# A change to a kernel

A Trainium2 kernel in Tile for eight cores. Each change is traced through the code before it is run; then its result is given, and at the end why.

## The reference

~~~python
import numpy as np
import jax
import jax.numpy as jnp
def _softmax(x, axis=-1):
    return jax.nn.softmax(x, axis=axis)
def _gelu(x):
    return jax.nn.gelu(x, approximate=True)
def _silu(x):
    return jax.nn.silu(x)
def _sigmoid(x):
    return jax.nn.sigmoid(x)
def _layernorm(x, axis=-1, eps=1e-05):
    m = jnp.mean(x, axis=axis, keepdims=True)
    v = jnp.var(x, axis=axis, keepdims=True)
    return (x - m) / jnp.sqrt(v + eps)
def _scatter_add(tgt, idx, src, axis=0):
    return tgt.at[idx].add(src)
def _segment_sum(src, seg, n):
    return jax.ops.segment_sum(src, seg, n)
kernel_name = 'mk_recurrent_d1_jaxref_r8_281d79'
def setup_float32(seed: int=0):
    np.random.seed(seed)
    _w = jnp.asarray
    def _L0_attn_setup():
        import math
        import jax, jax.numpy as jnp
        import numpy as np
        E = 128
        H = 16
        DH = E // H
        R = 8
        ALPHA = 16
        LORA_S = ALPHA / R
        def build_slopes(h):
            start = 2 ** (-2 ** (-(math.log2(h) - 3)))
            return jnp.asarray([start * start ** i for i in range(h)], dtype=jnp.float32)
        def _lora(x, W, A, Bm):
            return x @ W.T + x @ Bm.T @ A.T * LORA_S
        key = jax.random.key(0)
        ks = jax.random.split(key, 12)
        B, T = (2, 256)
        x = jax.random.normal(ks[0], (B, T, E), dtype=jnp.float32)
        def lin(k):
            return jax.random.normal(k, (E, E), dtype=jnp.float32) / math.sqrt(E)
        inp = {'x': x, 'Wq': lin(ks[1]), 'Aq': jax.random.normal(ks[2], (E, R)) * 0.01, 'Bq': jax.random.normal(ks[3], (R, E)) * 0.01, 'Wk': lin(ks[4]), 'Ak': jax.random.normal(ks[5], (E, R)) * 0.01, 'Bk': jax.random.normal(ks[6], (R, E)) * 0.01, 'Wv': lin(ks[7]), 'Av': jax.random.normal(ks[8], (E, R)) * 0.01, 'Bv': jax.random.normal(ks[9], (R, E)) * 0.01, 'Wp': lin(ks[10])}
        return inp
    _L0_attn_in = _L0_attn_setup()
    def _L0_ffn_setup():
        import jax, jax.numpy as jnp
        import numpy as np
        E, D, H = (8, 128, 512)
        B, S = (4, 512)
        TEMPERATURE = 1.0
        key = jax.random.key(0)
        ks = jax.random.split(key, 7)
        sc = 0.02
        return {'x': jax.random.normal(ks[0], (B, S, D), dtype=jnp.float32), 'W1': jax.random.normal(ks[1], (E, D, H), dtype=jnp.float32) * sc, 'b1': jax.random.normal(ks[2], (E, H), dtype=jnp.float32) * sc, 'W2': jax.random.normal(ks[3], (E, H, D), dtype=jnp.float32) * sc, 'b2': jax.random.normal(ks[4], (E, D), dtype=jnp.float32) * sc, 'Wr': jax.random.normal(ks[5], (D, E), dtype=jnp.float32) * sc, 'br': jax.random.normal(ks[6], (E,), dtype=jnp.float32) * sc}
    _L0_ffn_in = _L0_ffn_setup()
    _d = {'L0_attn_x': _L0_attn_in['x'], 'L0_attn_Wq': _L0_attn_in['Wq'], 'L0_attn_Aq': _L0_attn_in['Aq'], 'L0_attn_Bq': _L0_attn_in['Bq'], 'L0_attn_Wk': _L0_attn_in['Wk'], 'L0_attn_Ak': _L0_attn_in['Ak'], 'L0_attn_Bk': _L0_attn_in['Bk'], 'L0_attn_Wv': _L0_attn_in['Wv'], 'L0_attn_Av': _L0_attn_in['Av'], 'L0_attn_Bv': _L0_attn_in['Bv'], 'L0_attn_Wp': _L0_attn_in['Wp'], 'L0_ffn_W1': _L0_ffn_in['W1'], 'L0_ffn_b1': _L0_ffn_in['b1'], 'L0_ffn_W2': _L0_ffn_in['W2'], 'L0_ffn_b2': _L0_ffn_in['b2'], 'L0_ffn_Wr': _L0_ffn_in['Wr'], 'L0_ffn_br': _L0_ffn_in['br']}
    _x0 = _d['L0_attn_x']
    _d['L0_attn_x'] = jax.random.normal(jax.random.fold_in(jax.random.key(0), 1), (16, 256, 128), dtype=_x0.dtype)
    del _x0
    return _d
def reference_float32(L0_attn_x, L0_attn_Wq, L0_attn_Aq, L0_attn_Bq, L0_attn_Wk, L0_attn_Ak, L0_attn_Bk, L0_attn_Wv, L0_attn_Av, L0_attn_Bv, L0_attn_Wp, L0_ffn_W1, L0_ffn_b1, L0_ffn_W2, L0_ffn_b2, L0_ffn_Wr, L0_ffn_br):
    def _L0_attn_ref(x, Wq, Aq, Bq, Wk, Ak, Bk, Wv, Av, Bv, Wp):
        import math
        import jax, jax.numpy as jnp
        import numpy as np
        E = 128
        H = 16
        DH = E // H
        R = 8
        ALPHA = 16
        LORA_S = ALPHA / R
        def build_slopes(h):
            start = 2 ** (-2 ** (-(math.log2(h) - 3)))
            return jnp.asarray([start * start ** i for i in range(h)], dtype=jnp.float32)
        def _lora(x, W, A, Bm):
            return x @ W.T + x @ Bm.T @ A.T * LORA_S
        B, T, _ = x.shape
        slopes = build_slopes(H)
        q = _lora(x, Wq, Aq, Bq).reshape(B, T, H, DH).transpose(0, 2, 1, 3)
        k = _lora(x, Wk, Ak, Bk).reshape(B, T, H, DH).transpose(0, 2, 1, 3)
        v = _lora(x, Wv, Av, Bv).reshape(B, T, H, DH).transpose(0, 2, 1, 3)
        s = jnp.einsum('bhqd,bhkd->bhqk', q, k) / math.sqrt(DH)
        i = jnp.arange(T, dtype=jnp.float32)[:, None]
        j = jnp.arange(T, dtype=jnp.float32)[None, :]
        alibi = slopes[:, None, None] * (i - j)
        mask = jnp.triu(jnp.full((T, T), -jnp.inf, dtype=jnp.float32), 1)
        s = s + alibi[None] + mask
        p = jax.nn.softmax(s, axis=-1)
        o = jnp.einsum('bhqk,bhkd->bhqd', p, v).transpose(0, 2, 1, 3).reshape(B, T, E)
        return o @ Wp.T
    def _L0_ffn_ref(x, W1, b1, W2, b2, Wr, br):
        import jax, jax.numpy as jnp
        import numpy as np
        E, D, H = (8, 128, 512)
        B, S = (4, 512)
        TEMPERATURE = 1.0
        routing_logits = (x @ Wr + br) / TEMPERATURE
        routing_probs = jax.nn.softmax(routing_logits, axis=-1)
        indices = jnp.argmax(routing_probs, axis=-1)
        out = jnp.zeros_like(x)
        num_experts = W1.shape[0]
        for i in range(num_experts):
            mask = (indices == i).astype(x.dtype)[..., None]
            xi = x * mask
            h = jax.nn.relu(xi @ W1[i] + b1[i])
            out = out + (h @ W2[i] + b2[i])
        return out
    x = L0_attn_x
    xn = _layernorm(x, axis=-1)
    s = _L0_attn_ref(xn, L0_attn_Wq, L0_attn_Aq, L0_attn_Bq, L0_attn_Wk, L0_attn_Ak, L0_attn_Bk, L0_attn_Wv, L0_attn_Av, L0_attn_Bv, L0_attn_Wp)
    g = _silu(_L0_ffn_ref(xn, L0_ffn_W1, L0_ffn_b1, L0_ffn_W2, L0_ffn_b2, L0_ffn_Wr, L0_ffn_br))
    x = x + s * g
    return x
_drawn_inputs = setup_float32
def setup_float32(seed=0):
    import zlib
    import numpy as np
    out = dict(_drawn_inputs(seed))
    spreads = {}
    factors = {'L0_attn_Wq': 4.934,
     'L0_attn_Aq': 8.0,
     'L0_attn_Bq': 8.0,
     'L0_attn_Wk': 4.923,
     'L0_attn_Ak': 8.0,
     'L0_attn_Bk': 8.0,
     'L0_attn_Wv': 3.215,
     'L0_attn_Av': 8.0,
     'L0_attn_Bv': 8.0,
     'L0_attn_Wp': 3.233,
     'L0_ffn_W1': 5.006,
     'L0_ffn_b1': 8.0,
     'L0_ffn_W2': 4.081,
     'L0_ffn_b2': 5.131,
     'L0_ffn_Wr': 4.564,
     'L0_ffn_br': 8.0}
    for name, (base, spread) in spreads.items():
        noise = np.random.default_rng([zlib.crc32(name.encode()), seed]).standard_normal(out[name].shape)
        drawn = base * np.exp(spread * noise) if base else spread * noise
        out[name] = jnp.asarray(drawn.astype(out[name].dtype))
    for name, factor in factors.items():
        out[name] = (out[name] * factor).astype(out[name].dtype)
    return out
def setup_inputs():
    return {k: jnp.asarray(v).astype(jnp.bfloat16) for k, v in setup_float32(0).items()}
def reference(**inputs):
    out = reference_float32(**{k: v.astype(jnp.float32) for k, v in inputs.items()})
    return jax.tree.map(lambda v: v.astype(jnp.bfloat16), out)
~~~

## The kernel

This version passes the check below. Lines that stand in the diff are not repeated here, as marked.

~~~python
import numpy as np
import ml_dtypes
import concourse.bass as bass
import concourse.tile as tile
# ... lines 5 to 25 stand in the diff
    psel = np.zeros((128, 512))
    for g in range(4):
        for r in range(4):
            for d in range(8):
# ... lines 30 to 59 stand in the diff
        tc.psum_pool(name="pa", bufs=2) as pa,
        tc.psum_pool(name="pf", bufs=2) as pf,
        tc.psum_pool(name="py", bufs=1) as py,
        tc.psum_pool(name="pm", bufs=1) as pm,
# ... lines 64 to 178 stand in the diff
        nc.tensor.matmul(prl[:, 4], ones[:], wr[:], start=True, stop=True)
# ... lines 180 to 199 stand in the diff
        for c in range(4):
            nc.tensor.matmul(
                pidx[:, c // 2, c % 2], _bc(idx[:, c : c + 1], 1, 128), ident, start=True, stop=True
            )
        idxb = s.tile([128, 2, 256], BF, name="idxb")
# ... lines 205 to 352 stand in the diff
                            inc += bin(get_dma_mask_from_physical(ph, phys0)).count("1")
                        cc.wait_entry_barrier(synchronizes=[every[:]])
                        cc.wait_inc(cc.sems[b], inc, acquire=[every[:]])
                    else:
# ... lines 357 to 363 stand in the diff
                            routing_id=pa0.rid,
                            dma_engine_mask=get_dma_mask_from_physical(me, phys0),
                        )
        nc.sync.dma_start(out=orow[:, 0:2], in_=res[:].rearrange("p b c d -> p b (c d)"))
        ev = every[:].rearrange("p r b f -> p (r b) f")
        nc.sync.dma_start(out=orow[:, 2:9], in_=ev[:, 0:7])
        nc.scalar.dma_start(out=orow[:, 9:16], in_=ev[:, 7:14])
~~~

## The check

Each version is built for the chip and then run in the instruction-level simulator with its race detector on. The run must end, and the outputs must be finite and agree with the reference within bounds. A version can fail by a data race, a semaphore race, a deadlock, NaN or inf, wrong values, a read of memory that it has not written, or a refusal by the build. The simulator fills memory that was never written with NaN and refuses most reads of bytes that still belong to an earlier tile. Tile gives a tile its slot at its first write; tiles of one tag take their slots in the order in which the code first writes them, while other ready work may be reordered; a deadlock over slots is found when the kernel is built.

## Change 1, to the kernel above

~~~diff
--- before.py
+++ after.py
@@ -5,21 +5,20 @@
 from concourse import mybir
 from concourse.libnrt import PhysicalAddress, get_dma_mask_from_physical, logical_to_physical_core_id
 BF = mybir.dt.bfloat16
+F16 = mybir.dt.float16
 F32 = mybir.dt.float32
-FR = mybir.dt.float32r
 ACTF = mybir.ActivationFunctionType
 OP = mybir.AluOpType
 AX = mybir.AxisListType
 NEG = -1.0e30
+MROW = 11
+MSC = 64.0
 def input_shard_spec():
     return {"L0_attn_x": (("core_a", "core_b", "hbm"), None, None)}
 def _bc(ap, axis, n):
     shape = list(ap.shape)
     shape[axis] = n
     return ap.broadcast_to(shape)
-def _round_bits(v, bits):
-    m, e = np.frexp(v)
-    return np.ldexp(np.round(m * 2.0**bits) / 2.0**bits, e)
 def _consts():
     ident = np.eye(128)
     mask = np.where(np.arange(128)[None, :] > np.arange(128)[:, None], NEG, 0.0)
@@ -30,30 +29,29 @@
                 psel[(4 * g + r) * 8 + d, g * 128 + 32 * r + d] = 1.0
     jt = np.zeros((128, 256))
     for p in range(128):
-        if p % 32 in (8, 9):
+        if p % 32 in (8, 9, 10):
             jt[p] = np.arange(256)
-    sel = np.zeros((128, 8))
-    for p in range(128):
-        if p % 32 < 8:
-            sel[p, p % 32] = 1.0
-    cb = np.concatenate([ident, mask, psel, jt, sel, mask.T], axis=1).astype(ml_dtypes.bfloat16)
+        if p % 32 == MROW:
+            jt[p] = MSC
     start = 2.0 ** (-(2.0 ** (-(4 - 3))))
     slopes = [np.float32(start * start**i) for i in range(16)]
     al = np.zeros((128, 4), np.float32)
     for g in range(4):
         for r in range(4):
-            s = float(slopes[4 * g + r])
-            hi = _round_bits(s, 11)
-            al[32 * r + 8, g] = -hi
-            al[32 * r + 9, g] = -(s - hi)
-    return cb, al
+            s = np.float32(slopes[4 * g + r])
+            for k in range(3):
+                part = np.float32(s.astype(ml_dtypes.bfloat16))
+                al[32 * r + 8 + k, g] = -part
+                s = np.float32(s - part)
+    rank = np.tile(8.0 - np.arange(8), (128, 1))
+    return np.concatenate([ident, mask, mask, mask.T, mask.T, psel, jt, al, rank], axis=1).astype(ml_dtypes.bfloat16)
 def kernel(tc, ins, outs):
     nc = tc.nc
     x_d = ins["L0_attn_x"]
     out = outs[0]
-    cb_np, al_np = _consts()
+    cb_np = _consts()
     cb_d = nc.inline_tensor(cb_np, name="cb")
-    al_d = nc.inline_tensor(al_np, name="al")
+    NCB = cb_np.shape[1]
     with (
         tc.sbuf_pool(name="s", bufs=1) as s,
         tc.sbuf_pool(name="w", bufs=2) as w,
@@ -64,115 +62,124 @@
     ):
         x = s.tile([128, 2, 2, 128], BF, name="x")
         nc.sync.dma_start(out=x[:], in_=x_d[:, :, :].rearrange("b (p c) d -> p b c d", c=2))
-        cb = s.tile([128, 1160], BF, name="cb")
+        cb = s.tile([128, NCB], BF, name="cb")
         nc.scalar.dma_start(out=cb[:], in_=cb_d[:, :])
-        wq = {}
-        eng = {"q": nc.sync, "k": nc.scalar, "v": nc.sync, "p": nc.scalar}
-        for n in "qkvp":
-            wq[n] = s.tile([128, 128], BF, name="w" + n)
-            eng[n].dma_start(out=wq[n][:], in_=ins["L0_attn_W" + n][:, :])
-        la, lb = {}, {}
-        for n in "qkv":
-            la[n] = s.tile([128, 8], BF, name="la" + n)
-            nc.gpsimd.dma_start(out=la[n][:], in_=ins["L0_attn_A" + n][:, :])
-            lb[n] = s.tile([8, 128], BF, name="lb" + n)
-            nc.gpsimd.dma_start(out=lb[n][:], in_=ins["L0_attn_B" + n][:, :])
-        al = s.tile([128, 4], F32, name="al")
-        nc.gpsimd.dma_start(out=al[:], in_=al_d[:, :])
+        la = s.tile([128, 3, 32], BF, name="la")
+        nc.vector.memset(la[:], 0.0)
+        wqkv = s.tile([128, 3, 128], BF, name="wqkv")
+        wp = s.tile([128, 128], BF, name="wp")
+        lb = s.tile([128, 128], BF, name="lb")
+        aeng = [nc.sync, nc.scalar, nc.gpsimd]
+        beng = [nc.sync, nc.scalar, nc.gpsimd]
+        for i, n in enumerate("qkv"):
+            aeng[i].dma_start(out=la[:, i, 0:8], in_=ins["L0_attn_A" + n][:, :])
+            beng[i].dma_start(out=lb[32 * i : 32 * i + 8, :], in_=ins["L0_attn_B" + n][:, :])
+            (nc.sync, nc.scalar, nc.sync)[i].dma_start(out=wqkv[:, i], in_=ins["L0_attn_W" + n][:, :])
         wr = s.tile([128, 8], BF, name="wr")
         nc.gpsimd.dma_start(out=wr[:], in_=ins["L0_ffn_Wr"][:, :])
         br = s.tile([128, 8], BF, name="br")
         nc.gpsimd.dma_start(out=br[:], in_=_bc(ins["L0_ffn_br"][:].unsqueeze(0), 0, 128))
         b1 = s.tile([8, 512], BF, name="b1")
-        nc.gpsimd.dma_start(out=b1[:], in_=ins["L0_ffn_b1"][:, :])
+        nc.sync.dma_start(out=b1[:], in_=ins["L0_ffn_b1"][:, :])
         b2 = s.tile([8, 128], BF, name="b2")
-        nc.gpsimd.dma_start(out=b2[:], in_=ins["L0_ffn_b2"][:, :])
+        nc.scalar.dma_start(out=b2[:], in_=ins["L0_ffn_b2"][:, :])
         w1 = s.tile([128, 8, 512], BF, name="w1")
         w2 = s.tile([128, 8, 4, 128], BF, name="w2")
         for h in range(2):
             es = slice(4 * h, 4 * h + 4)
             nc.sync.dma_start(out=w1[:, es], in_=ins["L0_ffn_W1"][es].rearrange("e d h -> d e h"))
             nc.sync.dma_start(out=w2[:, es], in_=ins["L0_ffn_W2"][es].rearrange("e (p c) d -> p e c d", c=4))
+        nc.sync.dma_start(out=wp[:], in_=ins["L0_attn_Wp"][:, :])
         ident = cb[:, 0:128]
-        maskb = cb[:, 128:256]
-        psel = cb[:, 256:768]
-        jt = cb[:, 768:1024]
-        sel = cb[:, 1024:1032]
-        maskbT = cb[:, 1032:1160]
-        every = s.tile([128, 7, 2, 256], BF, name="every")
-        nc.gpsimd.memset(every[:], 0.0)
-        ones = s.tile([128, 128], BF, name="ones")
-        nc.gpsimd.memset(ones[:], 1.0)
-        identr = s.tile([128, 128], FR, name="identr")
-        nc.vector.tensor_copy(identr[:], ident)
+        mask2 = cb[:, 128:384].rearrange("p (n c) -> p n c", c=128)
+        maskT2 = cb[:, 384:640].rearrange("p (n c) -> p n c", c=128)
+        psel = cb[:, 640:1152]
+        jt = cb[:, 1152:1408]
+        alb = cb[:, 1408:1412]
+        rank = cb[:, 1412:1420]
+        tiny = s.tile([128, 4], F32, name="tiny")
+        mhalf = s.tile([128, 4], F32, name="mhalf")
+        wz = s.tile([128, 512], BF, name="wz")
+        nc.vector.memset(tiny[:], 1.0)
+        nc.vector.memset(wz[:], 0.0)
+        nc.gpsimd.memset(mhalf[:], -0.5)
+        tiny2 = s.tile([128, 4], F32, name="tiny2")
+        nc.gpsimd.tensor_tensor(tiny2[:], tiny[:], mhalf[:], OP.pow)
+        tiny3 = s.tile([128, 4], F32, name="tiny3")
+        nc.scalar.activation(tiny3[:], tiny[:], ACTF.Exp)
+        pz = py.tile([128, 512], F32, name="pz", tag="y")
+        for _ in range(8):
+            nc.tensor.matmul(pz[:], wz[:, 0:128], wz[:], start=True, stop=True)
+        al = s.tile([128, 4], F32, name="al")
+        nc.vector.tensor_copy(al[:], alb)
         st = s.tile([128, 4, 6], F32, name="st")
         mv = s.tile([128, 4, 2], F32, name="mv")
         rstd = s.tile([128, 4], F32, name="rstd")
-        xn = s.tile([128, 4, 128], FR, name="xn")
+        xn = s.tile([128, 4, 128], F16, name="xn")
         xc = x[:].rearrange("p b c d -> p (b c) d")
         for c in range(4):
             nc.vector.bn_stats(st[:, c], xc[:, c])
         for c in range(4):
             nc.vector.bn_aggr(mv[:, c], st[:, c])
         ve = s.tile([128, 4], F32, name="ve")
-        mhalf = s.tile([128, 4], F32, name="mhalf")
-        nc.gpsimd.memset(mhalf[:], -0.5)
         nc.vector.tensor_scalar(ve[:], mv[:, :, 1], 1e-5, None, OP.add)
         nc.gpsimd.tensor_tensor(rstd[:], ve[:], mhalf[:], OP.pow)
         for c in range(4):
             nc.vector.tensor_scalar(xn[:, c], xc[:, c], mv[:, c, 0:1], rstd[:, c : c + 1], OP.subtract, OP.mult)
         xT = s.tile([128, 4, 128], BF, name="xT")
-        pt = pm.tile([128, 4, 128], BF, name="pt", tag="m")
+        pt = pf.tile([128, 4, 128], BF, name="pt", tag="f")
         for c in range(4):
             nc.tensor.transpose(pt[:, c], xc[:, c], ident)
         nc.scalar.copy(xT[:], pt[:])
-        xnT = s.tile([128, 2, 256], FR, name="xnT")
-        xnTb = s.tile([128, 2, 256], BF, name="xnTb")
-        pt = pm.tile([128, 2, 2, 128], F32, name="pt", tag="m")
-        for c in range(4):
-            nc.tensor.matmul(pt[:, c // 2, c % 2], xn[:, c], identr[:], start=True, stop=True)
-        for b in range(2):
-            nc.scalar.copy(xnT[:, b].rearrange("d (p c) -> d p c", c=2), pt[:, b].rearrange("d c p -> d p c"))
-        nc.vector.tensor_copy(xnTb[:], xnT[:])
-        wT = {}
-        for n in "qkv":
-            cols = 128 if n == "v" else 512
-            rhs = ident if n == "v" else psel
-            ps = pf.tile([8, 512], F32, name="pla", tag="f")
-            nc.tensor.matmul(ps[:, :cols], la[n][:], rhs, start=True, stop=True)
-            lat = w.tile([8, 512], BF, name="lat")
-            nc.vector.tensor_scalar(lat[:, :cols], ps[:, :cols], 2.0, None, OP.mult)
-            ps = pf.tile([128, 512], F32, name="pw", tag="f")
-            nc.tensor.matmul(ps[:, :cols], wq[n][:], rhs, start=True, stop=False)
-            nc.tensor.matmul(ps[:, :cols], lb[n][:], lat[:, :cols], start=False, stop=True)
-            wT[n] = s.tile([128, cols], FR, name="wT" + n)
-            nc.scalar.activation(wT[n][:], ps[:, :cols], ACTF.Copy, scale=(1.0 / np.sqrt(8.0) if n == "q" else 1.0))
-        wpT = s.tile([128, 128], BF, name="wpT")
-        ps = pf.tile([128, 128], BF, name="pwp", tag="f")
-        nc.tensor.transpose(ps[:], wq["p"][:], ident)
-        nc.vector.tensor_scalar(wpT[:], ps[:], 0.5, None, OP.mult)
+        aT = s.tile([96, 128], BF, name="aT")
+        ps = pf.tile([96, 128], BF, name="paT", tag="f")
+        nc.tensor.transpose(ps[:], la[:].rearrange("p n r -> p (n r)"), ident)
+        nc.scalar.activation(aT[:], ps[:], ACTF.Copy, scale=2.0)
+        pab = pa.tile([128, 2, 512], F32, name="pab", tag="a")
+        pav = pm.tile([128, 128], F32, name="pav", tag="m")
+        for i in range(3):
+            dst = pab[:, i, 0:128] if i < 2 else pav[:]
+            nc.tensor.matmul(dst, aT[32 * i : 32 * i + 8, :], lb[32 * i : 32 * i + 8, :], start=True, stop=True)
+        we = s.tile([128, 3, 128], F16, name="we")
+        nc.vector.tensor_tensor(we[:, 0:2], pab[:, :, 0:128], wqkv[:, 0:2], OP.add)
+        nc.vector.tensor_tensor(we[:, 2], pav[:], wqkv[:, 2], OP.add)
+        xnT = s.tile([128, 2, 256], F16, name="xnT")
+        ptn = pm.tile([128, 2, 2, 128], F32, name="ptn", tag="m")
+        for c in range(4):
+            nc.tensor.matmul(ptn[:, c // 2, c % 2], xn[:, c], ident, start=True, stop=True)
+        pw = pa.tile([128, 2, 512], F32, name="pw", tag="a")
+        nc.tensor.matmul(pw[:, 0], we[:, 0], psel, start=True, stop=True)
+        nc.tensor.matmul(pw[:, 1], we[:, 1], psel, start=True, stop=True)
+        pwv = pf.tile([128, 128], F32, name="pwv", tag="f")
+        nc.tensor.matmul(pwv[:], we[:, 2], ident, start=True, stop=True)
+        wqT = s.tile([128, 512], F16, name="wqT")
+        wkT = s.tile([128, 512], F16, name="wkT")
+        wvT = s.tile([128, 128], F16, name="wvT")
+        nc.scalar.activation(wqT[:], pw[:, 0], ACTF.Copy, scale=1.0 / np.sqrt(8.0))
+        nc.scalar.copy(wkT[:], pw[:, 1])
+        nc.scalar.copy(wvT[:], pwv[:])
+        nc.scalar.copy(xnT[:, 0].rearrange("d (p c) -> d p c", c=2), ptn[:, 0].rearrange("d c p -> d p c"))
+        nc.vector.tensor_copy(xnT[:, 1].rearrange("d (p c) -> d p c", c=2), ptn[:, 1].rearrange("d c p -> d p c"))
         xnT2 = xnT[:].rearrange("d b t -> d (b t)")
         qT, kT = [], []
         for g in range(4):
-            ps = pf.tile([128, 512], F32, name="pq", tag="f")
-            nc.tensor.matmul(ps[:], wT["q"][:, g * 128 : g * 128 + 128], xnT2, start=True, stop=True)
-            qg = s.tile([128, 2, 256], FR, name=f"qT{g}")
-            nc.scalar.activation(qg[:].rearrange("p b t -> p (b t)"), ps[:], ACTF.Identity, bias=al[:, g : g + 1])
+            ps = pa.tile([128, 2, 512], F32, name="pqk", tag="a")
+            nc.tensor.matmul(ps[:, 0], wqT[:, g * 128 : g * 128 + 128], xnT2, start=True, stop=True)
+            nc.tensor.matmul(ps[:, 1], wkT[:, g * 128 : g * 128 + 128], xnT2, start=True, stop=True)
+            qg = s.tile([128, 2, 256], F16, name=f"qT{g}")
+            nc.scalar.activation(qg[:].rearrange("p b t -> p (b t)"), ps[:, 0], ACTF.Identity, bias=al[:, g : g + 1])
+            kg = s.tile([128, 2, 256], F16, name=f"kT{g}")
+            nc.vector.tensor_tensor(
+                kg[:], ps[:, 1].rearrange("p (b t) -> p b t", b=2), _bc(jt.unsqueeze(1), 1, 2), OP.add
+            )
             qT.append(qg)
-            ps = pf.tile([128, 512], F32, name="pk", tag="f")
-            nc.tensor.matmul(ps[:], wT["k"][:, g * 128 : g * 128 + 128], xnT2, start=True, stop=True)
-            kg = s.tile([128, 2, 256], FR, name=f"kT{g}")
-            nc.vector.tensor_tensor(
-                kg[:], ps[:].rearrange("p (b t) -> p b t", b=2), _bc(jt.unsqueeze(1), 1, 2), OP.add
-            )
             kT.append(kg)
-        v1 = s.tile([128, 4, 16, 9], BF, name="v1")
-        nc.gpsimd.memset(v1[:], 1.0)
-        ps = pm.tile([128, 4, 128], F32, name="pv", tag="m")
-        for c in range(4):
-            nc.tensor.matmul(ps[:, c], xnT2[:, c * 128 : c * 128 + 128], wT["v"][:], start=True, stop=True)
-        for c in range(4):
-            nc.scalar.copy(v1[:, c, :, 0:8], ps[:, c].rearrange("p (h d) -> p h d", d=8))
+        ones = s.tile([128, 128], BF, name="ones")
+        nc.gpsimd.memset(ones[:], 1.0)
+        nm = [s.tile([128, 2, 4, 32], BF, name=f"nm{b}") for b in range(2)]
+        mT = [s.tile([128, 2, 128], F16, name=f"mT{i}") for i in range(4)]
+        for b in range(2):
+            nc.gpsimd.memset(nm[b][:], 0.0)
         prl = pm.tile([128, 5, 8], F32, name="prl", tag="m")
         for c in range(4):
             nc.tensor.matmul(prl[:, c], xT[:, c], wr[:], start=True, stop=True)
@@ -180,20 +187,15 @@
         lg = s.tile([128, 5, 8], F32, name="lg")
         nc.vector.tensor_copy(lg[:], prl[:])
         lgc = s.tile([128, 4, 8], F32, name="lgc")
-        for c in range(4):
-            nc.vector.scalar_tensor_tensor(lgc[:, c], lg[:, 4], mv[:, c, 0:1], lg[:, c], OP.mult, OP.subtract)
-        nrs = s.tile([128, 4], F32, name="nrs")
-        nc.vector.tensor_scalar(nrs[:], rstd[:], -1.0, None, OP.mult)
-        for c in range(4):
-            nc.vector.scalar_tensor_tensor(lgc[:, c], lgc[:, c], nrs[:, c : c + 1], br[:], OP.mult, OP.add)
+        nc.vector.tensor_tensor(lgc[:], _bc(mv[:, :, 0:1], 2, 8), _bc(lg[:, 4:5], 1, 4), OP.mult)
+        nc.vector.tensor_tensor(lgc[:], lg[:, 0:4], lgc[:], OP.subtract)
+        nc.vector.tensor_tensor(lgc[:], lgc[:], _bc(rstd[:].unsqueeze(2), 2, 8), OP.mult)
+        nc.vector.tensor_tensor(lgc[:], lgc[:], _bc(br[:].unsqueeze(1), 1, 4), OP.add)
         lmx = s.tile([128, 4], F32, name="lmx")
         nc.vector.tensor_reduce(lmx[:], lgc[:], axis=AX.X, op=OP.max)
         eqm = s.tile([128, 4, 8], F32, name="eqm")
         nc.vector.tensor_tensor(eqm[:], lgc[:], _bc(lmx[:].unsqueeze(2), 2, 8), OP.is_equal)
-        rank = s.tile([128, 8], F32, name="rank")
-        for e in range(8):
-            nc.gpsimd.memset(rank[:, e : e + 1], float(8 - e))
-        nc.vector.tensor_tensor(eqm[:], eqm[:], _bc(rank[:].unsqueeze(1), 1, 4), OP.mult)
+        nc.vector.tensor_tensor(eqm[:], eqm[:], _bc(rank.unsqueeze(1), 1, 4), OP.mult)
         idx = s.tile([128, 4], BF, name="idx")
         nc.vector.tensor_reduce(idx[:], eqm[:], axis=AX.X, op=OP.max)
         pidx = pm.tile([128, 2, 2, 128], F32, name="pidx", tag="m")
@@ -205,148 +207,193 @@
         for b in range(2):
             nc.scalar.copy(idxb[:, b].rearrange("d (p c) -> d p c", c=2), pidx[:, b].rearrange("d c p -> d p c"))
         b1T = s.tile([128, 4, 8], F32, name="b1T")
-        ps = pm.tile([128, 4, 8], F32, name="pb1", tag="m")
-        b1v = b1[:].rearrange("e (p c) -> e p c", c=4)
-        for c in range(4):
-            nc.tensor.matmul(ps[:, c], b1v[:, :, c], ident[0:8, 0:8], start=True, stop=True)
-        nc.vector.tensor_copy(b1T[:], ps[:])
         xm = s.tile([128, 8, 512], BF, name="xm")
-        xnTb2 = xnTb[:].rearrange("d b t -> d (b t)")
         idxb2 = idxb[:].rearrange("d b t -> d (b t)")
-        for e in range(8):
+        def ffn_bias():
+            ps = pf.tile([128, 4, 8], F32, name="pb1", tag="f")
+            b1v = b1[:].rearrange("e (p c) -> e p c", c=4)
+            for c in range(4):
+                nc.tensor.matmul(ps[:, c], b1v[:, :, c], ident[0:8, 0:8], start=True, stop=True)
+            nc.scalar.copy(b1T[:], ps[:])
+        def ffn_mask(e):
             mk = w.tile([128, 512], BF, name="mk")
             nc.vector.tensor_scalar(mk[:], idxb2, float(8 - e), None, OP.is_equal)
-            nc.gpsimd.tensor_tensor(xm[:, e], mk[:], xnTb2, OP.mult)
+            nc.gpsimd.tensor_tensor(xm[:, e], mk[:], xnT2, OP.mult)
+        v1 = s.tile([128, 4, 16, 9], F16, name="v1")
+        nc.gpsimd.memset(v1[:], 1.0)
+        def vproj():
+            ps = pm.tile([128, 4, 128], F32, name="pv", tag="m")
+            for c in range(4):
+                nc.tensor.matmul(ps[:, c], xnT2[:, c * 128 : c * 128 + 128], wvT[:], start=True, stop=True)
+            nc.scalar.copy(v1[:, :, :, 0:8], ps[:].rearrange("p c (h d) -> p c h d", d=8))
+        wpT = s.tile([128, 128], BF, name="wpT")
+        def wp_prep():
+            ps = pf.tile([128, 128], BF, name="pwp", tag="f")
+            nc.tensor.transpose(ps[:], wp[:], ident)
+            nc.scalar.activation(wpT[:], ps[:], ACTF.Copy, scale=0.5)
         yT = py.tile([128, 512], F32, name="yT", tag="y")
-        state = {"n": 0}
-        def ffn(e):
+        hq = []
+        def ffn_up(n):
+            e, c = divmod(n, 4)
             w1v = w1[:, e].rearrange("d (p c) -> d p c", c=4)
-            for c in range(4):
-                ps = pf.tile([128, 512], F32, name="ph", tag="f")
-                nc.tensor.matmul(ps[:], w1v[:, :, c], xm[:, e], start=True, stop=True)
-                h = w.tile([128, 512], BF, name="h", bufs=4)
-                if e < 6:
-                    nc.scalar.activation(h[:], ps[:], ACTF.Relu, bias=b1T[:, c, e : e + 1])
-                else:
-                    nc.vector.tensor_scalar(h[:], ps[:], b1T[:, c, e : e + 1], 0.0, OP.add, OP.max)
-                nc.tensor.matmul(yT[:], w2[:, e, c], h[:], start=(e == 0 and c == 0), stop=False)
-            if e == 7:
+            ps = pf.tile([128, 512], F32, name="ph", tag="f")
+            nc.tensor.matmul(ps[:], w1v[:, :, c], xm[:, e], start=True, stop=True)
+            h = w.tile([128, 512], BF, name="h", bufs=4)
+            if n % 5 < 3:
+                nc.scalar.activation(h[:], ps[:], ACTF.Relu, bias=b1T[:, c, e : e + 1])
+            else:
+                nc.vector.tensor_scalar(h[:], ps[:], b1T[:, c, e : e + 1], 0.0, OP.add, OP.max)
+            hq.append((e, c, h))
+        def ffn_down():
+            e, c, h = hq.pop(0)
+            nc.tensor.matmul(yT[:], w2[:, e, c], h[:], start=(e == 0 and c == 0), stop=False)
+            if e == 7 and c == 3:
                 ob = _bc(ones[0:8, 0:1], 1, 512)
                 nc.tensor.matmul(yT[:], b2[:], ob, start=False, stop=True)
-        nm = [s.tile([128, 4, 32], BF, name=f"nm{b}") for b in range(2)]
-        mT = [s.tile([128, 128], BF, name=f"mT{b}") for b in range(2)]
-        for b in range(2):
-            nc.gpsimd.memset(nm[b][:], 0.0)
-        def pass1(b, g):
-            m3 = mx[b]
-            for rr in range(2):
-                S = pa.tile([128, 2, 512], F32, name="S", tag="a")
-                for k in range(2):
-                    r = 2 * rr + k
-                    q = qT[g][32 * r : 32 * r + 10, b]
-                    kk = kT[g][32 * r : 32 * r + 10, b]
-                    nc.tensor.matmul(S[:, k, 0:128], q[:, 0:128], kk[:, 0:128], start=True, stop=False, skip_group_check=True)
-                    nc.tensor.matmul(S[:, k, 128:384], q[:, 128:256], kk[:, 0:256], start=False, stop=False, skip_group_check=True)
-                for k in range(2):
-                    nc.tensor.matmul(S[:, k, 0:128], ident, maskb, start=False, stop=False, skip_group_check=True)
-                    nc.tensor.matmul(S[:, k, 256:384], ident, maskb, start=False, stop=True, skip_group_check=True)
-                nc.vector.tensor_reduce(
-                    m3[:, g, 2 * rr : 2 * rr + 2, :],
-                    S[:, :, 0:384].rearrange("p k (n c) -> p k n c", c=128),
-                    axis=AX.X,
-                    op=OP.max,
+        mx = [s.tile([128, 4, 4, 3], F32, name=f"mx{b}") for b in range(2)]
+        def rows(n):
+            b, g, rr = n // 8, (n // 2) % 4, n % 2
+            return b, g, rr
+        def pass1(n):
+            b, g, rr = rows(n)
+            S = pa.tile([128, 2, 512], F32, name="S", tag="a")
+            for k in range(2):
+                r = 2 * rr + k
+                q = qT[g][32 * r : 32 * r + MROW, b]
+                kk = kT[g][32 * r : 32 * r + MROW, b]
+                nc.tensor.matmul(S[:, k, 0:128], q[:, 0:128], kk[:, 0:128], start=True, stop=False, skip_group_check=True)
+                nc.tensor.matmul(S[:, k, 128:384], q[:, 128:256], kk[:, 0:256], start=True, stop=False, skip_group_check=True)
+            for k in range(2):
+                dg = S[:, k].rearrange("p (n c) -> p n c", c=128)[:, 0:4:2][:, 0:2]
+                nc.tensor.matmul(dg, ident, mask2, start=False, stop=True, skip_group_check=True)
+            nc.vector.tensor_reduce(
+                mx[b][:, g, 2 * rr : 2 * rr + 2, :],
+                S[:, :, 0:384].rearrange("p k (n c) -> p k n c", c=128),
+                axis=AX.X,
+                op=OP.max,
+            )
+        def fold(b, hf):
+            i = 2 * b + hf
+            gs = slice(2 * hf, 2 * hf + 2)
+            nmv = nm[b][:, :, :, gs].rearrange("p q r g -> p q g r")
+            nc.vector.tensor_copy(nmv[:, 0], mx[b][:, gs, :, 0])
+            nc.vector.tensor_tensor(nmv[:, 1], mx[b][:, gs, :, 1], mx[b][:, gs, :, 2], OP.max)
+            ps = pf.tile([128, 2, 128], BF, name="pmT", tag="f")
+            for q in range(2):
+                nc.tensor.transpose(ps[:, q], nm[b][:, q].rearrange("p r i -> p (r i)"), ident)
+            nc.scalar.activation(mT[i][:], ps[:], ACTF.Copy, scale=-1.0 / MSC)
+            for g in range(2 * hf, 2 * hf + 2):
+                nc.sync.dma_start(
+                    out=qT[g][MROW : MROW + 97 : 32, b], in_=mT[i][g : g + 97 : 32].rearrange("p q t -> p (q t)")
                 )
-        mx = [s.tile([128, 4, 4, 3], F32, name=f"mx{b}") for b in range(2)]
-        def fold(b):
-            nmv = nm[b][:, :, 0:8].rearrange("p r (g q) -> p g r q", q=2)
-            nc.vector.tensor_scalar(nmv[:, :, :, 0], mx[b][:, :, :, 0], -1.0, None, OP.mult)
-            m1 = w.tile([128, 4, 4], F32, name="m1")
-            nc.vector.tensor_tensor(m1[:], mx[b][:, :, :, 1], mx[b][:, :, :, 2], OP.max)
-            nc.vector.tensor_scalar(nmv[:, :, :, 1], m1[:], -1.0, None, OP.mult)
-            ps = pm.tile([128, 128], BF, name="pmT", tag="m")
-            nc.tensor.transpose(ps[:], nm[b][:].rearrange("p r i -> p (r i)"), ident)
-            nc.vector.tensor_copy(mT[b][:], ps[:])
         o = s.tile([128, 2, 2, 128], BF, name="o")
         oT = s.tile([128, 2, 256], BF, name="oT")
-        def pass2(b):
-            po = pm.tile([128, 2, 16, 9], F32, name="po", tag="m")
-            for g in range(4):
-                for rr in range(2):
-                    S = pa.tile([128, 2, 512], F32, name="S", tag="a")
-                    for k in range(2):
-                        r = 2 * rr + k
-                        q = qT[g][32 * r : 32 * r + 10, b]
-                        kk = kT[g][32 * r : 32 * r + 10, b]
-                        nc.tensor.matmul(S[:, k, 0:256], kk[:, 0:128], q[:, 0:256], start=True, stop=False, skip_group_check=True)
-                        nc.tensor.matmul(S[:, k, 256:384], kk[:, 128:256], q[:, 128:256], start=False, stop=False, skip_group_check=True)
-                        for blk, qb in ((0, 0), (1, 1), (2, 1)):
-                            sl = _bc(sel[32 * r : 32 * r + 8, 2 * g + qb : 2 * g + qb + 1], 1, 128)
-                            nc.tensor.matmul(
-                                S[:, k, blk * 128 : blk * 128 + 128],
-                                sl,
-                                mT[b][32 * r : 32 * r + 8, :],
-                                start=False,
-                                stop=False,
-                                skip_group_check=True,
-                            )
-                    for k in range(2):
-                        nc.tensor.matmul(S[:, k, 0:128], ident, maskbT, start=False, stop=False, skip_group_check=True)
-                        nc.tensor.matmul(S[:, k, 256:384], ident, maskbT, start=False, stop=True, skip_group_check=True)
-                    P = w.tile([128, 2, 384], BF, name="P", bufs=3)
-                    nc.scalar.activation(P[:], S[:, :, 0:384], ACTF.Exp)
-                    for k in range(2):
-                        hh = 4 * g + 2 * rr + k
-                        nc.tensor.matmul(po[:, 0, hh], P[:, k, 0:128], v1[:, 2 * b, hh], start=True, stop=True, skip_group_check=True)
-                        nc.tensor.matmul(po[:, 1, hh], P[:, k, 128:256], v1[:, 2 * b, hh], start=True, stop=False, skip_group_check=True)
-                        nc.tensor.matmul(po[:, 1, hh], P[:, k, 256:384], v1[:, 2 * b + 1, hh], start=False, stop=True, skip_group_check=True)
+        pend = {}
+        po = {}
+        def pass2(n):
+            b, g, rr = rows(n)
+            S = pa.tile([128, 2, 512], F32, name="S", tag="a")
+            for k in range(2):
+                r = 2 * rr + k
+                q = qT[g][32 * r : 32 * r + MROW + 1, b]
+                kk = kT[g][32 * r : 32 * r + MROW + 1, b]
+                nc.tensor.matmul(S[:, k, 0:256], kk[:, 0:128], q[:, 0:256], start=True, stop=False, skip_group_check=True)
+                nc.tensor.matmul(S[:, k, 256:384], kk[:, 128:256], q[:, 128:256], start=True, stop=False, skip_group_check=True)
+            for k in range(2):
+                dg = S[:, k].rearrange("p (n c) -> p n c", c=128)[:, 0:4:2][:, 0:2]
+                nc.tensor.matmul(dg, ident, maskT2, start=False, stop=True, skip_group_check=True)
+            P = w.tile([128, 2, 384], F16, name="P", bufs=3)
+            nc.scalar.activation(P[:], S[:, :, 0:384], ACTF.Exp)
+            pend[n] = P
+        def pv(n):
+            b, g, rr = rows(n)
+            P = pend.pop(n)
+            if n % 8 == 0:
+                po[b] = pm.tile([128, 2, 16, 9], F32, name="po", tag="m")
+            p = po[b]
+            for k in range(2):
+                hh = 4 * g + 2 * rr + k
+                nc.tensor.matmul(p[:, 0, hh], P[:, k, 0:128], v1[:, 2 * b, hh], start=True, stop=True, skip_group_check=True)
+                nc.tensor.matmul(p[:, 1, hh], P[:, k, 128:256], v1[:, 2 * b, hh], start=True, stop=False, skip_group_check=True)
+                nc.tensor.matmul(p[:, 1, hh], P[:, k, 256:384], v1[:, 2 * b + 1, hh], start=False, stop=True, skip_group_check=True)
+        def norm(b):
+            p = po[b]
             rc = w.tile([128, 2, 16], F32, name="rc")
-            nc.vector.reciprocal(rc[:], po[:, :, :, 8])
+            nc.vector.reciprocal(rc[:], p[:, :, :, 8])
             nc.vector.tensor_tensor(
-                o[:, b].rearrange("p q (h d) -> p q h d", d=8), po[:, :, :, 0:8], _bc(rc[:].unsqueeze(3), 3, 8), OP.mult
+                o[:, b].rearrange("p q (h d) -> p q h d", d=8), p[:, :, :, 0:8], _bc(rc[:].unsqueeze(3), 3, 8), OP.mult
             )
             pt = pf.tile([128, 2, 128], BF, name="poT", tag="f")
             for qb in range(2):
                 nc.tensor.transpose(pt[:, qb], o[:, b, qb], ident)
             nc.vector.tensor_copy(oT[:, b], pt[:].rearrange("d q t -> d (q t)"))
-        for b in range(2):
-            for g in range(4):
-                pass1(b, g)
-            fold(b)
-        for e in range(8):
-            ffn(e)
         th = s.tile([128, 512], F32, name="th")
         gT = s.tile([128, 2, 256], BF, name="gT")
-        nc.scalar.activation(th[:], yT[:], ACTF.Tanh, scale=0.5)
-        nc.vector.scalar_tensor_tensor(gT[:].rearrange("d b t -> d (b t)"), th[:], 1.0, yT[:], OP.add, OP.mult)
         gt = s.tile([128, 2, 2, 128], BF, name="gt")
-        pt = pf.tile([128, 2, 2, 128], BF, name="pgt", tag="f")
-        for b in range(2):
-            gv = gT[:, b].rearrange("d (p c) -> d p c", c=2)
-            for c in range(2):
-                nc.tensor.transpose(pt[:, b, c], gv[:, :, c], ident)
-        nc.vector.tensor_copy(gt[:], pt[:])
+        def gate():
+            nc.scalar.activation(th[:], yT[:], ACTF.Tanh, scale=0.5)
+            nc.vector.scalar_tensor_tensor(gT[:].rearrange("d b t -> d (b t)"), th[:], 1.0, yT[:], OP.add, OP.mult)
+            pt = pf.tile([128, 2, 2, 128], BF, name="pgt", tag="f")
+            for b in range(2):
+                gv = gT[:, b].rearrange("d (p c) -> d p c", c=2)
+                for c in range(2):
+                    nc.tensor.transpose(pt[:, b, c], gv[:, :, c], ident)
+            nc.vector.tensor_copy(gt[:], pt[:])
         res = s.tile([128, 2, 2, 128], BF, name="res")
         orow = out[:, :, :].rearrange("b (p c) d -> p b (c d)", c=2)
         def final(b):
-            ps = pm.tile([128, 2, 128], F32, name="pao", tag="m")
+            ps = pf.tile([128, 2, 128], F32, name="pao", tag="f")
             ov = oT[:, b].rearrange("d (p c) -> d p c", c=2)
             for c in range(2):
                 nc.tensor.matmul(ps[:, c], ov[:, :, c], wpT[:], start=True, stop=True)
             t = w.tile([128, 2, 128], F32, name="t")
             nc.vector.tensor_tensor(t[:], ps[:], gt[:, b], OP.mult)
             nc.vector.tensor_tensor(res[:, b], t[:], x[:, b], OP.add)
+        every = s.tile([128, 7, 2, 256], BF, name="every")
+        SK = 6
+        nf = 0
+        ffn_bias()
+        for e in range(8):
+            ffn_mask(e)
+        for i in range(16 + SK + 1):
+            if i < 16:
+                pass1(i)
+            if SK <= i < 16 + SK:
+                pass2(i - SK)
+            if i == 0:
+                vproj()
+            for _ in range(2):
+                if nf < 32 and i >= 1:
+                    ffn_up(nf)
+                    nf += 1
+                    if len(hq) > 2:
+                        ffn_down()
+            if nf == 32:
+                while hq:
+                    ffn_down()
+            if i - SK - 1 >= 0:
+                pv(i - SK - 1)
+            if i < 16 and i % 4 == 3:
+                fold(i // 8, (i // 4) % 2)
+            if i == 2:
+                wp_prep()
+            if i == 3:
+                nc.gpsimd.memset(every[:], 0.0)
+            if i == SK + 8:
+                norm(0)
+            if i == 18:
+                gate()
+                final(0)
+        norm(1)
+        final(1)
         groups = [list(range(8))]
-        pass2(0)
-        final(0)
-        pass2(1)
-        final(1)
         with tc.collective(replica_groups=groups, shared_outs=[every[:]], sems=2) as cc:
             for b in range(2):
                 for arm in tc.SwitchCoreId([mybir.EngineType.Pool], n=256):
                     base = arm.logical - arm.logical % 8
-                    rank = arm.logical % 8
+                    rank_ = arm.logical % 8
                     phys0 = logical_to_physical_core_id(base, arm.node_id_4) % 128
-                    if rank == 0:
+                    if rank_ == 0:
                         inc = 0
                         for r in range(1, 8):
                             ph = logical_to_physical_core_id(base + r, arm.node_id_4) % 128
@@ -357,7 +404,7 @@
                         me = int(arm) % 128
                         pa0 = PhysicalAddress.from_phys(phys0)
                         cc.remote_dma(
-                            every[:, rank - 1, b],
+                            every[:, rank_ - 1, b],
                             res[:, b].rearrange("p c d -> p (c d)"),
                             remote_sem=cc.sems[b],
                             pid=pa0.pnc,
~~~

### Trace

1. The diff, in order.
- Header and `_consts`: float32r becomes `F16`; `MROW = 11`, `MSC = 64.0`; ALiBi slopes split into three bf16 parts; one constant array holds `al` and `rank`.
- Loads: `la` [128,3,32], `lb` [128,128], `wqkv`, `wp`; new queues.
- Warm-up: `pz` in pool `py` tag `y`; `tiny*`; `mhalf` set earlier.
- Projections: `aT`, `pab`/`pw`/`pqk` in `pa` tag `a` (2 banks each), `pav`/`ptn`/`pv` in `pm`, others in `pf`; q/k/v data in F16.
- Router: wide `tensor_tensor` forms, `rank` from `cb`.
- FFN: split into `ffn_up` and `ffn_down` with list `hq`.
- `pass1`: 11 rows, second score matmul now `start=True`, one merged mask matmul `dg`.
- `fold`: half batches; DMA puts the row maximum into row 11 of `qT`.
- `pass2`: 12 rows, second score matmul `start=True`, `sel` matmuls removed, merged mask; `pv`, `norm`, `gate` split out.
- Main loop: software pipeline with `SK = 6`; collective renames `rank` to `rank_`.

2. Constants. Widths are 128 + 4·128 + 512 + 256 + 4 + 8 = 1420. The slices are `ident` 0:128, `mask2` 128:384, `maskT2` 384:640, `psel` 640:1152, `jt` 1152:1408, `alb` 1408:1412, `rank` 1412:1420. All match the concatenation order. The slope parts are rounded to bf16 before subtraction, so storing them as bf16 loses nothing. The local name `rank` no longer clashes with the core rank because of `rank_`.

3. Loads and LoRA. Is an unwritten byte of `la` or `lb` read? `nc.vector.memset(la[:], 0.0)` covers all 96 columns before the DMAs of `la[:, i, 0:8]`. `lb` has only rows 32i to 32i+7 written, and the matmul reads exactly `lb[32 * i : 32 * i + 8, :]`. The three matmuls start at partitions 0, 32 and 64, so they are different row tiles; the Trainium skill (PSUM page) warns of two row tiles in one bank. Their outputs are `pab[:, 0]`, `pab[:, 1]` and `pav`, which are three banks. Closed.
The product is out[m,n] = Σ_r 2·A[m,r]·B[r,n], added to W, then transposed through `psel` or `ident`. That is the reference's W + 2AB.

4. PSUM slots. `pa` 2 × 2 banks, `pf` 2, `py` 1, `pm` 1: total 8. `pz` is never read and yields to `yT`. In `pm` the order is `pav`, `ptn`, `prl`, `pidx`, `pv`, `po[0]`, `po[1]`. `pv(0)` runs at i = 7, after `vproj` at i = 0; `pv(7)` and `norm(0)` are both at i = 14; `pv(8)` allocates `po[1]` at i = 15. The last reader of `po[0]` is therefore written before the next claim. No cycle.

5. FFN pipeline. Ups run two per trip from i = 1, so `nf` is 32 at i = 16. `hq` holds at most 3 before `ffn_down`, and `h` has 4 buffers. At i = 16 `while hq` drains, and (7,3) adds the bias matmul with `stop=True`. `gate()` is at i = 18. The first down is (0,0) with `start=True`. Closed.

6. Fold timing. `fold` is called at i = 3, 7, 11, 15 for n = 0–3, 4–7, 8–11, 12–15. `pass2(n)` is traced at i = n + 6: 6, 10, 14, 18 for the first of each group. Each follows its fold. `P` has 3 buffers and `pend` holds at most 2. Closed.

7. Row 11. `qT[g][MROW : MROW + 97 : 32, b]` names partitions 11, 43, 75, 107; `mT[i][g : g + 97 : 32]` names g, 32+g, 64+g, 96+g. `nm` flattens (r, i) with i = g, so the rows agree. `kT` row 11 is zero from `psel` plus `MSC`, giving 64 · (−max/64) = −max. Rows 0–10 read by `pass1` exclude it. The rounding of the maximum is the same for every key of a query, so it cancels in the softmax.

8. Router. `lgc` = (lg − mean·colsum)·rstd + br, the same sign as the reference. `ones` is set before the `prl[:, 4]` matmul. Closed.

9. Score groups. `pass1`, k = 0, bank k of `S`, in tensor-queue order:
`nc.tensor.matmul(S[:, k, 0:128], ..., start=True, ...)`
`nc.tensor.matmul(S[:, k, 128:384], ..., start=True, ...)`
`nc.tensor.matmul(dg, ident, mask2, start=False, stop=True, ...)`.
`S[:, k]` is 512 fp32, exactly one 2 KiB bank. `dg` takes blocks 0 and 2, which are columns 0:128 and 256:384.
Does the second `start=True` disturb columns 0:128? The Trainium skill (PSUM page) says that a first matmul clears the written bits over the whole bank on the quadrants it writes, leaving the data. All outputs span 128 partitions, so all four quadrants are cleared. After the second matmul, bits are set for columns 128:384 only. The mask matmul then overwrites columns 0:128 and adds on 256:384. Matmul writes land in program order, so this is the same on every schedule.
The removed code had `start=False` on the second matmul, which relies on bits already cleared by the first for the whole bank.

10. Effect in `pass1`. Block 0 is the bare mask, whose row maximum is 0. The shift for queries 0–127 is then 0 instead of the true maximum. By itself a shift cancels in softmax.

11. Effect in `pass2`. `S[:, k, 0:256]` is written with `start=True`; `S[:, k, 256:384]` with `start=True` clears the bits of 0:256; then `dg` with `maskT2` overwrites 0:128. Columns 128:256 keep their scores, since no later matmul touches them, and 256:384 adds correctly.
Block 0 holds the keys 0–127 against queries 0–127. Its scores become 0 or −1e30, so `P` is 1 on allowed keys and 0 elsewhere. `v1` column 8 then sums the count of keys, at least 1 for the diagonal, so the reciprocal is finite.
Thus queries 0–127 of both batches and all 16 heads get a plain mean of v over earlier tokens, with q·k and ALiBi lost. The reference has slopes up to about 0.7 per token and weights scaled by almost 5, so its softmax is far from uniform there. Half of the attention rows are wrong.

12. Does the kernel get past the rest? The two k banks differ, so row tiles of r = 2rr and 2rr+1 do not share a bank. Queries 128–255 have a correct maximum from blocks 1 and 2, so `exp` stays near 1 in F16. Block 0 gives exactly 1. No inf or NaN appears. All `S` columns 0:384 are written before being read. The mix of F16 and bf16 matmul operands (`we` with `psel`, `xn` with `ident`) is not addressed as illegal; the Trainium skill does not say. `every` is zeroed at i = 3, ahead of the collective; the collective lines are not judged.

13. Weighing. The one fault found is certain: the second `start=True` in each `S` bank makes the mask matmul replace the block-0 scores. It raises no error and stays finite. A build refusal over mixed 16-bit dtypes is only a remote possibility. The forecast is finite but wrong outputs, in the first 128 query positions.

Verdict before the run: it gives wrong values (chance of passing: 5 in 100).

### Result

The version gave wrong values.

~~~text
AssertionError: relative error 6.934958e-01 > 2e-2
assert 0.6934957720121904 < 0.02
~~~

## Trying a fix

Steps 9 to 11 found this fault. The relative error 6.934958e-01 against 2e-2 fits block 0 of `S` losing its scores: the second `start=True` in each bank makes `dg` overwrite them. Only those two flags, in `pass1` and `pass2`, need to return to `start=False`.

~~~diff
--- before.py
+++ after.py
@@ -263,5 +263,5 @@
                 kk = kT[g][32 * r : 32 * r + MROW, b]
                 nc.tensor.matmul(S[:, k, 0:128], q[:, 0:128], kk[:, 0:128], start=True, stop=False, skip_group_check=True)
-                nc.tensor.matmul(S[:, k, 128:384], q[:, 128:256], kk[:, 0:256], start=True, stop=False, skip_group_check=True)
+                nc.tensor.matmul(S[:, k, 128:384], q[:, 128:256], kk[:, 0:256], start=False, stop=False, skip_group_check=True)
             for k in range(2):
                 dg = S[:, k].rearrange("p (n c) -> p n c", c=128)[:, 0:4:2][:, 0:2]
@@ -299,5 +299,5 @@
                 kk = kT[g][32 * r : 32 * r + MROW + 1, b]
                 nc.tensor.matmul(S[:, k, 0:256], kk[:, 0:128], q[:, 0:256], start=True, stop=False, skip_group_check=True)
-                nc.tensor.matmul(S[:, k, 256:384], kk[:, 128:256], q[:, 128:256], start=True, stop=False, skip_group_check=True)
+                nc.tensor.matmul(S[:, k, 256:384], kk[:, 128:256], q[:, 128:256], start=False, stop=False, skip_group_check=True)
             for k in range(2):
                 dg = S[:, k].rearrange("p (n c) -> p n c", c=128)[:, 0:4:2][:, 0:2]
~~~

The first matmul clears the whole bank's bits, so the second overwrites its clear columns and leaves the first one's bits set. The merged mask `dg` then adds on blocks 0 and 2. No slot, wait or byte count changes. The remaining risk is a numerical fault hidden by the large error, in the F16 operands or the row 11 shift. The shift is rounded once per query and cancels, so a pass is likely. Chance of passing: 91 in 100.

The patched version passed the check.

The pass confirms the two flags together; neither hunk was tested alone, and the patched version was not run on a chip. The patch cures the fault: the scores of block 0 stay in the sum, and no wait is added. It gives up only the two new `start=True` flags; the merged `dg` matmuls, row 11 and the pipeline stay. The printed code shows no other place to mend.

## Why change 1 failed

The deciding rule is on the Trainium skill's PSUM page: a matmul with `start=True` clears the written bits, not the data, over the whole bank on the quadrants it writes. Before the change, `start=False` on the second score matmul protected the first one's bits, while its own columns, already cleared, were overwritten as wanted. The page reports the same clearing on trn2 silicon, without an error, so a chip would be harmed.

The trace in hindsight. The forecast before the first run was right, and steps 9 and 11 decided it; both hold, save that step 11 counts query 0 among the wrong rows: it has one allowed key, so its softmax is 1 with or without its score. The failing run had already shown that the mixed F16 and bf16 operands of step 12 build and end in a comparison of values, and the pass of the patched version shows that they agree with the reference within bounds, in the simulator. Step 10's remark that a shift cancels holds while `exp` stays within the range of F16. Step 12 left the collective lines unjudged, and nothing in the finding rests on them.

To carry over. When a change sets `start=True` on a second matmul into a PSUM bank whose first group is still to be accumulated onto, list the bank's matmuls in order and check whose written bits the new start clears on the quadrants that it writes, even where the columns are disjoint.
